# A change to a kernel

A Trainium2 kernel in raw Bass. Each change is traced through the code before it is run; then its result is given, and at the end why.

## The inputs

From the reference program:

~~~python
kernel_name = 'mk_seq_preln_d1_jaxref_r4_5a07e1'
~~~

The reference program's inputs, by name, type and shape:

~~~text
L0_attn_x: float32 [8, 1024, 256]
L0_attn_W_q: float32 [256, 256]
L0_attn_W_k: float32 [256, 256]
L0_attn_W_v: float32 [256, 256]
L0_attn_W_o: float32 [256, 256]
L0_attn_log_c: float32 []
L0_attn_beta: float32 []
L0_attn_attention_bias: float32 []
L0_ffn_kernel: bfloat16 [256, 256]
L0_ffn_input_scale: float32 [1]
L0_ffn_kernel_scale: float32 [1]
L0_ffn_bias: bfloat16 [256]
~~~

## The kernel

This version passes the check below. Parts that the changes do not touch are left out, as marked.

~~~python
import math
from contextlib import ExitStack
import concourse.bass as bass
from concourse import mybir
ALU = mybir.AluOpType
ACT = mybir.ActivationFunctionType
AX = mybir.AxisListType
F32 = mybir.dt.float32
BF16 = mybir.dt.bfloat16
I32 = mybir.dt.int32
P = 128
ACT_SET = "natural_log_exp_and_others"
# ... lines 13 to 17 left out
B, S, D = 8, 1024, 256
H, DH = 16, 16
HG, HPG = 4, 4
GT = 4
GTOK = GT * P
NG = B * S // GTOK
KT = S // P
RD = 18
RU = 19
HB = 32
NS = 16
VW = DH + NS
PW = 2 * DH + NS
STEPS = HG * KT
N = NG * STEPS
UNIT = 4
RING = 4
# ... lines 35 to 62 stand in the diff
               + [("R", 0, i, bank) for i, bank in ((5, 6), (1, 7), (6, 6), (2, 7), (7, 6), (3, 7))])
FIRST_PLACE = {(kind, n, i): j for j, (kind, n, i, bank) in enumerate(FIRST_FILLS)}
class Shared:
    pass
class Steps:
    def __init__(self, eng, sem, start):
        self.eng, self.sem, self.start, self.n = eng, sem, start, 0
    def __call__(self, ins):
        ins.then_inc(self.sem, 1)
        self.n += 1
        self.eng.wait_ge(self.sem, self.start + self.n)
    def mark(self, ins):
        ins.then_inc(self.sem, 1)
        self.n += 1
    def settle(self):
        self.eng.wait_ge(self.sem, self.start + self.n)
# ... lines 79 to 85 left out
def _sb(nc, ctx, name, shape, dt=F32):
    return ctx.enter_context(nc.sbuf_tensor(name, shape, dt))
def _sem(nc, ctx, name):
    return ctx.enter_context(nc.semaphore(name))
def setup_stage(nc, ctx, g, scratch, kraw, kval, ktmp, ktmp2):
# ... lines 91 to 97 left out
    v_steps, to_act, to_dve, g_steps, const_rdy = (
        _sem(nc, ctx, n) for n in ("v_steps", "to_act", "to_dve", "g_steps", "const_rdy"))
    own = {}
    def sync(sp):
        for k, w in enumerate((g.W_q, g.W_k, g.W_v, g.W_o)):
            sp.dma_start(wraw[:, k], w.rearrange("(c p) d -> p c d", p=P)).then_inc(w_in, 16)
        for k, a in enumerate((g.log_c, g.beta, g.attention_bias, g.input_scale, g.kernel_scale)):
            sp.dma_start(srow[0:1, k:k + 1], a.rearrange("(a n) -> a n", a=1)).then_inc(s_in, 16)
        sp.dma_start(brow, g.ffn_bias.rearrange("(a n) -> a n", a=1)).then_inc(s_in, 16)
    def sync_kernel(sp):
        sp.dma_start(kraw, g.ffn_w.rearrange("(c p) d -> p c d", p=P)).then_inc(k_in, 16)
    def pool_first(pool):
        step = Steps(pool, g_steps, 0)
# ... lines 111 to 152 left out
    def vector(v):
        step = Steps(v, v_steps, 0)
        v.wait_ge(sc_ps, 2)
        step(v.tensor_copy(t[:, 0:5], g.ps[:, 0, 0:5]))
        step.mark(v.tensor_copy(g.bias_b[:, :], g.ps[:, 1, 0:D]))
        step(v.tensor_scalar(t[:, 20:22], t[:, 0:2], -1.0, None, ALU.mult))
        v.tensor_tensor(t[:, 6:8], t[:, 0:2], t[:, 20:22], ALU.min).then_inc(to_act, 1)
        step(v.tensor_scalar(t[:, 22:24], t[:, 0:2], 0.0, None, ALU.max))
        v.wait_ge(to_dve, 2)
        v.tensor_tensor(g.sc[:, 0:2], t[:, 22:24], t[:, 10:12], ALU.add).then_inc(to_act, 1)
        v.wait_ge(to_act, 2)
        v.wait_ge(to_dve, 4)
        step(v.reciprocal(t[:, 24:25], t[:, 13:14]))
        step(v.tensor_scalar(t[:, 25:26], t[:, 24:25], g.C_SP, t[:, 13:14], ALU.mult, ALU.add))
        step(v.tensor_scalar(g.SQC, t[:, 25:26], 0.5, None, ALU.mult))
        step(v.reciprocal(g.ISQC, g.SQC))
        step(v.tensor_scalar(g.NEGB, g.C_BP, g.ISQC, -1.0, ALU.mult, ALU.mult))
        step(v.tensor_scalar(g.M2SC, g.SQC, -2.0, None, ALU.mult))
        step(v.tensor_scalar(t[:, 19:20], t[:, 2:3], -1.0, None, ALU.mult))
        step(v.tensor_tensor(t[:, 18:19], t[:, 19:20], t[:, 19:20], ALU.subtract))
        step(v.tensor_scalar(t[:, 14:15], g.ISQC, -EPS, None, ALU.add))
        v.tensor_scalar(t[:, 15:16], t[:, 14:15], g.SQC, None, ALU.mult).then_inc(to_act, 1)
        v.wait_ge(to_dve, 7)
        step(v.tensor_tensor(t[:, 26:27], t[:, 16:17], t[:, 17:18], ALU.subtract))
        step(v.tensor_scalar(g.ZS, t[:, 26:27], g.ISQC, 0.5, ALU.mult, ALU.mult))
        step(v.reciprocal(g.INV_SIN, t[:, 3:4]))
        step(v.reciprocal(g.INV_SK, t[:, 4:5]))
        step(v.tensor_scalar(g.S_OUT, t[:, 3:4], t[:, 4:5], None, ALU.mult))
        v.sem_inc(const_rdy, 1)
        own["v"] = step.n
    def vector_kernel(v):
        step = Steps(v, v_steps, own["v"])
# ... lines 185 to 203 left out
def newton(v, step, x, y, t, times):
    for _ in range(times):
        step(v.tensor_tensor(t, y, y, ALU.mult))
        step(v.scalar_tensor_tensor(t, t, -0.5, x, ALU.mult, ALU.mult))
        step(v.scalar_tensor_tensor(y, t, 1.5, y, ALU.add, ALU.mult))
# ... lines 209 to 217 left out
def at(table, slot, half):
    return [key for key, where in table.items() if where == (slot, half) or (half, where) == (1, (slot, BOTH))]
def begun(table, slot):
    return [key for key, where in table.items() if where == (slot, BOTH)]
def halves(part, items):
    items = list(items)
    return items if part is None else items[:len(items) // 2] if part == 0 else items[len(items) // 2:]
def project_stage(nc, ctx, g, a, uses):
# ... lines 226 to 231 left out
    qkv = sb("qkv", [P, GT, 3 * H, DH])
    sqr = sb("sqr", [P, 3 * D])
    ss, y, y2 = (sb(n, [P, GT, 3 * H]) for n in ("ss", "y", "y2"))
    nrm, e, rp, tn, tt, f, a4 = (sb(n, [P, GT, 2 * H]) for n in ("nrm", "e", "rp", "tn", "tt", "f", "a4"))
    vg = sb("vg", [P, GT, H])
    rows = sb("rows", [P, 2, GT, H, HB])
    amax = sb("amax", [P, 2 * H])
    amax_r = sb("amax_r", [2 * H, 1])
    amx = sb("amx", [1, 2, 2 * H])
    prod = sb("prod", [1, 3, H])
# ... lines 242 to 250 stand in the diff
    def qkv_of(n):
# ... lines 252 to 258 stand in the diff
        pool.wait_ge(xn_rdy, 1)
        step(pool.memset(rows[:, :, :, :, DH:], 0.0))
        step(pool.memset(a.vals[:, :, :, :, DH:VW], 0.0))
        step(pool.memset(rows[:, 0, :, :, 16:17], 1.0))
        step(pool.memset(rows[:, 1, :, :, 17:18], -1.0))
        setup.await_eab(pool)
        for kt in range(KT):
            for half in range(2):
                ones = a.vals[half * 64:half * 64 + 64, :, kt, :, DH + 2 * kt + half]
                step(pool.tensor_scalar(ones, ones, g.EAB[half * 64:half * 64 + 64], None, ALU.add))
        assert step.n == ZEROED
    ZEROED = 4 + NS
    def sync(sp, n, k):
# ... lines 272 to 278 stand in the diff
            if n == 0:
                sp.wait_ge(p_copied, len(FIRST_FILLS))
            else:
                sp.wait_ge(a.b7_copied, uses.after(("R", n, 3 if n == 1 else 7)))
            sp.dma_start(g.q_d[b, :, :, toks], a.q_T[:, n % 3]).then_inc(a.stored, 16)
            sp.dma_start(g.k_d[b, :, :, toks], a.k_T[:, b % 2, :, toks]).then_inc(a.stored, 16)
            sp.wait_ge(v_rdy, 2 * n + 2)
            sp.dma_start(g.v_d[b, :, kts, :], a.vals[:, b % 2, kts].rearrange("p k c r -> p k (c r)")).then_inc(
                a.stored, 16)
            sp.wait_ge(rows_rdy, 2 * n + 2)
            sp.dma_start(g.rk_d[b, :, :, kts], a.rk[:, b % 2, :, kts]).then_inc(a.stored, 16)
    def first_sync(sp, which):
        if which == 0:
            sp.dma_start(xt[:, :, :], g.x_g[0]).then_inc(x_in, 16)
        elif which == 1:
            sp.dma_start(a.x1[:, :, :], g.x_g[1]).then_inc(x1_in, 16)
        else:
            sp.wait_ge(p_filled, FIRST_PLACE["X", 0, 1] + 1)
            sp.dma_start(xt[:, :, :], g.x_g[2]).then_inc(x_in, 16)
    def fill(pe, n, key, bank, part=None):
        kind, i = key
        if kind == "X":
            for t in halves(part, range(GT)):
                ins = pe.transpose(bank[:, t * P:(t + 1) * P], x_of(n)[:, t, i * P:(i + 1) * P], g.ident[:, :])
        elif kind == "M":
# ... lines 304 to 307 left out
        elif kind == "R":
            qk, hg = i // HG, i % HG
# ... lines 310 to 317 left out
            pe.wait_ge(amax_r_rdy, n + 1)
            ins = pe.transpose(bank[0:1, 0:2 * H], amax_r[:, :], g.ident[0:2 * H, 0:2 * H])
        return ins
    def tensor(pe, n, key, part=None):
        kind, i = key
        if part != 1:
            if uses.before((kind, n, i)):
                pe.wait_ge(a.b7_copied, uses.before((kind, n, i)))
            else:
                pe.wait_ge(p_copied, len(FIRST_FILLS))
# ... lines 328 to 334 stand in the diff
    def first_tensor(pe, j):
        kind, n, i, bank = FIRST_FILLS[j]
        emptied = [k + 1 for k in range(j) if FIRST_FILLS[k][3] == bank]
        if kind == "M":
            emptied.append(FIRST_PLACE["X", n, 1] + 1)
        if emptied:
            pe.wait_ge(p_copied, max(emptied))
        if kind == "X":
            pe.wait_ge(xn_rdy, n + 1)
        if kind == "R":
            pe.wait_ge(rows_rdy, 2 * n + 2 - i // HG)
        fill(pe, n, (kind, i), g.ps[:, bank, :]).then_inc(p_filled, 1)
    def first_largest(pe, i):
        if i == 0:
            pe.wait_ge(p_copied, FIRST_PLACE["M", 1, 7] + 1)
        fill(pe, 0, ("A", i), g.ps[:, 6 + i, :]).then_inc(a_filled, 1)
# ... lines 351 to 353 left out
    def first_scalar(act, j):
        kind, n, i, bank = FIRST_FILLS[j]
        src = g.ps[:, bank, :]
        act.wait_ge(p_filled, j + 1)
        if kind == "X":
            act.activation(xnT[:, i, :], src, ACT.Copy).then_inc(p_copied, 1)
        elif kind == "M":
            t, half = i // 2, i % 2
            act.activation(qkv_of(n)[:, t, 24 * half:24 * (half + 1), :].rearrange("p h d -> p (h d)"),
                           src[:, 0:384], ACT.Copy).then_inc(p_copied, 1)
            if half == 1:
                act.wait_ge(p_copied, j + 1)
                if n == 1:
                    act.wait_ge(reduced, t + 1)
                act.activation(squares(t), qkv_of(n)[:, t].rearrange("p h d -> p (h d)"), ACT.Square).then_inc(squared, 1)
        else:
            qk, hg = i // HG, i % HG
            dst = a.k_T[:, 0, hg, 0:GTOK] if qk else a.q_T[:, 0, hg, :]
            act.activation(dst, src, ACT.Copy).then_inc(p_copied, 1)
    def copy(v, n, key):
# ... lines 374 to 378 left out
        else:
            bank = g.ps[:, 6 + i, :]
            v.wait_ge(a_filled, i + 1)
        if kind == "X":
            v.tensor_copy(xnT[:, i, :], bank).then_inc(a.b7_copied, 1)
        elif kind == "M":
# ... lines 385 to 387 left out
        elif kind == "R":
            qk, hg = i // HG, i % HG
# ... lines 390 to 396 left out
        elif i == 0:
            v.tensor_reduce(amax_r[:, :], bank[0:2 * H, 0:P], AX.X, ALU.max).then_inc(amax_r_rdy, 1)
# ... lines 399 to 401 left out
        else:
            pairs = ((0, 0),) if u == 0 else ((0, 1), (1, 0), (1, 1))
            step = Steps(v, o_steps, 14 * b + 4 * u)
# ... lines 405 to 408 left out
                step.mark(v.tensor_tensor(prod[:, j, :], amx[:, uq, 0:H], amx[:, uk, H:], ALU.mult))
            step.settle()
            for j, (uq, uk) in enumerate(pairs):
                step.mark(v.tensor_reduce(prod[:, j, 0:HG], prod[:, j, :].rearrange("p (g h) -> p g h", g=HG), AX.X,
                                          ALU.max))
            step.settle()
            for j, (uq, uk) in enumerate(pairs):
                o = ((2 * b + uq) * 2 + uk) * HG
                step.mark(v.tensor_scalar(a.opens[:, o:o + HG], prod[:, j, 0:HG], EPS, None, ALU.is_gt))
            step.settle()
# ... lines 419 to 425 stand in the diff
        for t in range(GT):
            v.wait_ge(squared, GT * n + t + 1)
            v.tensor_reduce(ss[:, t, :], squares(t).rearrange("p (h d) -> p h d", d=DH), AX.X, ALU.add).then_inc(
# ... lines 429 to 439 stand in the diff
            v.wait_ge(p_filled, len(FIRST_FILLS))
        vector(v, n, 23, step)
        scale_rows(v, n, (1, 0) if n == 0 else (1,))
    def scale_rows(v, n, which):
        for qk in which:
            v.tensor_tensor(rows[:, qk, :, :, 0:DH], qkv_of(n)[:, :, qk * H:(qk + 1) * H, :],
                            f[:, :, qk * H:(qk + 1) * H].unsqueeze(3).broadcast_to([P, GT, H, DH]),
                            ALU.mult).then_inc(rows_rdy, 1)
    def vector(v, n, k, first=None):
        b, u = n // 2, n % 2
        step = first or Steps(v, d_steps, PER * (n - 2) + sum(count for slot, count in OWN.items() if slot < k))
        xt, qkv = x_of(n), qkv_of(n)
        yqk, ssqk = y[:, :, 0:2 * H], ss[:, :, 0:2 * H]
        if k == 0:
            if n == 1:
                v.wait_ge(x1_in, 16)
# ... lines 456 to 459 left out
            step.settle()
            for t in range(GT):
                step.mark(v.bn_aggr(mv[:, t, :], stats[:, t, :]))
            step.settle()
            step(v.tensor_scalar(veps[:, :], mv[:, :, 1], EPS, None, ALU.add))
        if k == 1:
            root_guess(v, step, veps[:, :], rstd[:, :])
            newton(v, step, veps[:, :], rstd[:, :], rtmp[:, :], 3)
        if k == 2:
            for t in range(GT):
# ... lines 470 to 490 stand in the diff
                v.wait_ge(a.pv_done, 2 * STEPS * (b - 1))
                v.wait_ge(a.stored, 64 * n)
            for odd in range(2):
                v.tensor_tensor(a.vals[:, b % 2, u * GT:(u + 1) * GT, :, VW * odd:VW * odd + DH],
                                qkv[:, :, 2 * H + odd::2, :],
                                vg[:, :, odd::2].unsqueeze(3).broadcast_to([P, GT, H // 2, DH]),
                                ALU.mult).then_inc(v_rdy, 1)
        if k == 21:
            v.wait_ge(e_rdy, n + 1)
            step(v.tensor_scalar(rp[:, :, :], e[:, :, :], 1.0, None, ALU.add))
# ... lines 501 to 505 left out
        if k == 22:
            step.mark(v.tensor_tensor(tt[:, :, :], tn[:, :, :], tn[:, :, :], ALU.mult))
            step.mark(v.tensor_tensor(f[:, :, 0:H], tn[:, :, 0:H], yqk[:, :, 0:H], ALU.mult))
            step.mark(v.scalar_tensor_tensor(f[:, :, H:], tn[:, :, H:], 2.0, yqk[:, :, H:], ALU.mult, ALU.mult))
            step(v.tensor_scalar(a4[:, :, :], a4[:, :, :], 4.0, A_FLOOR, ALU.mult, ALU.max))
            step(v.reciprocal(rp[:, :, :], a4[:, :, :]))
        if k == 23:
            if n >= 4:
                v.wait_ge(a.stored, 64 * n)
            step.mark(v.tensor_copy(rows[:, 0, :, :, 17], tt[:, :, 0:H]))
            step.mark(v.tensor_copy(rows[:, 0, :, :, 18], rp[:, :, 0:H]))
# ... lines 517 to 525 stand in the diff
    p.first_scalar, p.first_vector, p.p_steps, p.scale_rows = first_scalar, first_vector, p_steps, scale_rows
    p.v_rdy, p.p_copied = v_rdy, p_copied
    return p
def finish_stage(nc, ctx, g, prefix, on, b7_filled, b7_copied, uses):
    def sb(name, shape, dt=F32):
        return _sb(nc, ctx, prefix + name, shape, dt)
    xt = sb("xt", [P, GT, D])
    sq = sb("osq", [P, GT, H, DH])
    ss, y, y2 = (sb("o" + n, [P, GT, H]) for n in ("ss", "y", "y2"))
    ocT = sb("ocT", [P, 2, GTOK])
    x1 = sb("x1", [P, GT, D])
    stats, mv = sb("stats", [P, GT, 6]), sb("mv", [P, GT, 2])
    veps, rstd, rtmp, rmax = (sb(n, [P, GT]) for n in ("veps", "rstd", "rtmp", "rmax"))
    xb, xq = sb("xb", [P, GT, D], BF16), sb("xq", [P, GT, D], BF16)
    scaled = sq
    xqT, yb = xb[:, :, :].rearrange("p t d -> p (t d)").rearrange("p (c n) -> p c n", c=2), xq
    vf, sp1, sp2 = xt[:, :, :].rearrange("p t d -> p (t d)"), sq[:, :, :, :].rearrange("p t h d -> p (t h d)"), \
        ocT[:, :, :].rearrange("p c n -> p (c n)")
# ... lines 544 to 557 stand in the diff
        kind, i = key
        bank = g.ps[:, 7, :]
        if part != 1:
            if uses.before((kind, n, i)):
                pe.wait_ge(b7_copied, uses.before((kind, n, i)))
            if kind == "T" and i == 0:
                pe.wait_ge(oc_rdy, n + 1)
            if kind == "Q":
                pe.wait_ge(xq_rdy, n + 1)
        if kind == "T":
            for t in halves(part, range(GT)):
# ... lines 569 to 607 left out
                            ALU.mult).then_inc(b7_copied, 1)
    def vector(v, n, k, on_rdy=None):
        step = Steps(v, steps_v, PER * n + sum(count for slot, count in OWN.items() if slot < k))
        if k == 3:
            if on_rdy is not None:
                v.wait_ge(*on_rdy)
            step(v.tensor_tensor(sq[:, :, :, :], on[:, :, :, :], on[:, :, :, :], ALU.mult))
        if k == 4:
            step(v.tensor_reduce(ss[:, :, :], sq[:, :, :, :], AX.X, ALU.add))
            step(v.tensor_scalar(ss[:, :, :], ss[:, :, :], EPS * EPS, None, ALU.max))
        if k == 6:
# ... lines 619 to 625 stand in the diff
                            ALU.mult).then_inc(oc_rdy, 1)
        if k == 21:
            v.wait_ge(b7_copied, uses.after(("W", n, 1)))
            for t in range(GT):
                step.mark(v.bn_stats(stats[:, t, :], x1[:, t, :]))
            step.settle()
            for t in range(GT):
                step.mark(v.bn_aggr(mv[:, t, :], stats[:, t, :]))
            step.settle()
            step(v.tensor_scalar(veps[:, :], mv[:, :, 1], EPS, None, ALU.add))
        if k == 22:
            root_guess(v, step, veps[:, :], rstd[:, :])
            newton(v, step, veps[:, :], rstd[:, :], rtmp[:, :], 3)
        if k == 23:
            for t in range(GT):
                step.mark(v.tensor_scalar(xb[:, t, :], x1[:, t, :], mv[:, t, 0:1], rstd[:, t:t + 1],
                                          ALU.subtract, ALU.mult))
            step.settle()
        if k == 24:
            step(v.tensor_scalar(vf, xb[:, :, :].rearrange("p t d -> p (t d)"), g.INV_SIN, None, ALU.mult))
            step(v.tensor_scalar(sp1.bitcast(I32), vf.bitcast(I32), 0x7F800000, None, ALU.bitwise_and))
        if k == 25:
            step(v.tensor_scalar(sp1, sp1, 2.0 ** -6, 1.5 * 2.0 ** 20, ALU.max, ALU.mult))
# ... lines 649 to 658 stand in the diff
            for t in range(GT):
                ins = v.scalar_tensor_tensor(x1[:, t, :], yb[:, t, :], rmax[:, t:t + 1], x1[:, t, :],
                                             ALU.add, ALU.add)
            ins.then_inc(res_rdy, 1)
        assert step.n == OWN.get(k, 0), (k, step.n)
    (l_steps, l_scaled, l_filled, l_act, l_vec) = (
        _sem(nc, ctx, prefix + "last_" + n) for n in ("steps", "scaled", "filled", "act", "vec"))
    LAST_OWN = {27: 1, 28: 2, 29: 7, 30: 4}
    LAST = NG - 1
    def last_early(v, k):
        step = Steps(v, l_steps, sum(count for slot, count in LAST_OWN.items() if slot < k))
# ... lines 670 to 672 left out
        assert step.n == LAST_OWN.get(k, 0), (k, step.n)
    def last_heads(v, step, hs, pieces):
        count = hs.stop - hs.start
        if 27 in pieces:
            step(v.tensor_tensor(sq[:, :, hs, :], on[:, :, hs, :], on[:, :, hs, :], ALU.mult))
        if 28 in pieces:
            step(v.tensor_reduce(ss[:, :, hs], sq[:, :, hs, :], AX.X, ALU.add))
            step(v.tensor_scalar(ss[:, :, hs], ss[:, :, hs], EPS * EPS, None, ALU.max))
        if 29 in pieces:
            root_guess(v, step, ss[:, :, hs], y[:, :, hs])
            newton(v, step, ss[:, :, hs], y[:, :, hs], y2[:, :, hs], 2)
        if 30 in pieces:
            newton(v, step, ss[:, :, hs], y[:, :, hs], y2[:, :, hs], 1)
            step(v.tensor_scalar(y[:, :, hs], y[:, :, hs], g.ZS, 1.0, ALU.mult, ALU.min))
        if 31 in pieces:
            v.tensor_tensor(scaled[:, :, hs, :], on[:, :, hs, :],
                            y[:, :, hs].unsqueeze(3).broadcast_to([P, GT, count, DH]), ALU.mult).then_inc(l_scaled, 1)
# ... lines 690 to 743 left out
    def last_vector(v, largest_weight, general_flag):
        step = Steps(v, l_steps, sum(LAST_OWN.values()))
# ... lines 746 to 761 left out
        newton(v, step, veps[:, :], rstd[:, :], rtmp[:, :], 3)
# ... lines 763 to 771 left out
        step(v.tensor_reduce(rmax[:, :], xt[:, :, :], AX.X, ALU.max, apply_absolute_value=True))
# ... lines 773 to 791 left out
def emit_layer(nc, g):
    with ExitStack() as ctx:
# ... lines 794 to 796 left out
        a.q_T = sb("q_T", [P, 3, HG, GTOK])
        a.k_T = sb("k_T", [P, 2, HG, S])
        a.vals = sb("vals", [P, 2, KT, H // 2, PW])
        a.rk = sb("rk", [P, 2, H, KT])
        a.opens = sb("opens", [1, NG * 2 * HG], I32)
# ... lines 802 to 806 left out
        cm = sb("cm", [P, NG * HG])
# ... lines 808 to 817 left out
        def in_step(G, s, half):
            found = []
            if s % KT == SUM_STEPS % KT and half == 0:
                x = HG * G + (s - SUM_STEPS) // KT
                if 0 <= x < NG * HG and G < NG:
                    found.append(("S", x // HG, x % HG))
            found += [(kind, n, i) for n, k in finished(G, s) for kind, i in at(finish_uses(n), k, half)]
            found += [(kind, n, i) for n, k in projected(G, s) for kind, i in at(project_uses(n), k, half)]
            if G == 0:
                found += [(kind, 1, i) for kind, i in at(FIRST_USES, s, half)]
            return found
        def projected(G, s):
            slots = [(2, k) for k in ([], [], [0, 1], [2, 3])[s]] if G == 0 and s < 4 else [(2, STEPS * G + s)]
            slots += [(n, STEPS * (G + 2 - n) + s + EARLY) for n in range(3, NG)]
            return [(n, k) for n, k in slots if 0 <= k < PROJECT_SLOTS]
        def project_uses(n):
            return SECOND_USES if n == 2 else PROJECT_USES
        def finished(G, s):
            slots = [(n, STEPS * (G - 1 - n) + s) for n in range(LAST - 1)]
            slots += [(LAST - 1, k) for k in SHORT_SLOTS.get(s, (s,)) if G == LAST]
            return [(n, k) for n, k in slots if 0 <= k < FINISH_SLOTS]
# ... lines 839 to 842 left out
        for n in range(N):
            first_use[n] = len(uses.place)
            for half in range(2):
                for key in in_step(n // STEPS, n % STEPS, half):
                    uses.add(key)
        uses.add(("S", LAST, HG - 1))
        project = project_stage(nc, ctx, g, a, uses)
# ... lines 850 to 863 left out
        def opened(n):
            G, hg, kt = split(n)
            return (G * 2 + kt // UNIT) * HG + hg
# ... lines 867 to 873 left out
        with nc.Block() as block:
            @block.sync
            def _(sp):
                def load_rq(x):
                    G, hg = x // HG, x % HG
                    b, u = G // 2, G % 2
                    if hg == 0:
                        sp.wait_ge(a.stored, 64 * (G + 1))
                    if x:
                        sp.wait_ge(m_rdy, KT * x)
                        sp.wait_ge(rqb_in, 16 * x)
                    rq = g.q_d[b, RU - 1::HB, hg, u * GTOK:(u + 1) * GTOK]
                    sp.dma_start(rqb[:, :, :], rq.unsqueeze(0).broadcast_to([P, HPG, GTOK])).then_inc(rqb_in, 16)
                project.first_sync(sp, 0)
                setup.sync(sp)
                project.first_sync(sp, 1)
                setup.sync_kernel(sp)
                project.first_sync(sp, 2)
                project.sync(sp, 0, 34)
                load_rq(0)
                for n in range(N):
                    G, s = n // STEPS, n % STEPS
                    if n % KT == UNIT and n + KT < N:
                        load_rq(n // KT + 1)
                    if n == 21:
                        project.sync(sp, 1, 34)
                    if n == N - 3:
                        finish.sync(sp, LAST, 2)
                    for m, k in finished(G, s):
                        finish.sync(sp, m, k)
                    for m, k in projected(G, s):
                        project.sync(sp, m, k)
                finish.last_sync(sp, await_flag)
                sp.wait_ge(a.stored, 64 * NG)
            @block.gpsimd
            def _(pool):
                setup.pool_first(pool)
                project.pool_zero(pool, setup)
            @block.tensor
            def _(pe):
                def turned(n, i):
                    if n == 0:
                        pe.wait_ge(project.p_copied, FIRST_PLACE["R", n, i] + 1)
                    else:
                        pe.wait_ge(a.b7_copied, uses.after(("R", n, i)))
                def distances(n, second):
# ... lines 920 to 923 left out
                    if not second:
                        turned(G, hg)
                        turned(2 * b + kt // 4, HG + hg)
# ... lines 927 to 936 left out
                def values(n):
# ... lines 938 to 940 left out
                    pe.wait_ge(project.v_rdy, 2 * (2 * b + kt // 4 + 1))
                    if n == 0:
                        pe.wait_ge(project.p_copied, FIRST_PLACE["R", 0, 7] + 1)
# ... lines 944 to 949 left out
                def turn_sums(G, hg):
                    x = HG * G + hg
# ... lines 952 to 956 left out
                def use(kind, n, i, part=None):
# ... lines 958 to 961 left out
                    else:
                        project.tensor(pe, n, (kind, i), part)
# ... lines 964 to 970 left out
                for j, (kind, n, i, bank) in enumerate(FIRST_FILLS):
                    if (kind, n, i) == ("M", 0, 0):
                        setup.await_weights(pe)
                    if (kind, n, i) == ("R", 0, 4):
                        project.first_largest(pe, 0)
                    project.first_tensor(pe, j)
                    if (kind, n, i) == ("R", 0, 0):
                        project.first_largest(pe, 1)
# ... lines 979 to 981 left out
                        project.await_largest(pe)
                for n in range(N):
                    G, s = n // STEPS, n % STEPS
                    if n + 1 < N:
                        distances(n + 1, 1)
                    if n != 2:
                        distances(n + 2, 0)
                    both = [(kind, m, i) for m, k in projected(G, s) for kind, i in begun(project_uses(m), k)]
                    both += [(kind, m, i) for m, k in finished(G, s) for kind, i in begun(finish_uses(m), k)]
                    if G == 0:
                        both += [(kind, 1, i) for kind, i in begun(FIRST_USES, s)]
                    for key in in_step(G, s, 0):
                        use(*key)
                    if n == 2:
# ... lines 996 to 1002 stand in the diff
                        pe.wait_ge(project.p_copied, len(FIRST_FILLS))
                        keep_busy_again(7, 5)
                    if n >= 1:
                        values(n - 1)
                    for key in in_step(G, s, 1):
                        use(*key, 1 if key in both else None)
                    if unused:
                        keep_busy(first_use[n])
                values(N - 1)
                use("S", LAST, HG - 1)
# ... lines 1013 to 1019 left out
            def _(act):
                act.preload_act_table_set(ACT_SET)
                exponent = act.alloc_register("exponent")
                def first_copies(kinds, n, numbers):
                    for j, (kind, m, i, bank) in enumerate(FIRST_FILLS):
                        if kind in kinds and m == n and i in numbers:
                            project.first_scalar(act, j)
                def other_copies():
                    first_copies("R", 0, (1, 2, 3, 5, 6, 7))
# ... lines 1029 to 1033 left out
                        act.wait_ge(d_rdy, n + 1)
                        if n >= RING:
                            act.wait_ge(pv_done, n - RING + 1)
                        act.activation(U[:, n % RING].rearrange("p b n -> p (b n)"), chunk(n), ACT.Ln,
                                       scale=-2.0 / EPS, bias=1.0).then_inc(freed, 1)
                def power(n, *logs):
                    for done in logs:
                        act.wait_ge(done, n + 1)
                    act.activation(U[:, n % RING], U[:, n % RING], ACT.Exp, scale=exponent).then_inc(exp_done, 1)
                def unit(n0, is_open):
                    if is_open and n0:
# ... lines 1045 to 1051 stand in the diff
                            power(n - 1, ln_open)
                        log(n, is_open)
                        if not is_open and n > n0:
# ... lines 1055 to 1061 stand in the diff
                            act.sem_inc(ln_open, UNIT)
                        for m, k in projected(G, s):
                            project.scalar(act, m, k)
                setup.scalar_weights(act)
                first_copies("X", 0, range(2))
                setup.scalar_constants(act)
# ... lines 1068 to 1074 stand in the diff
                act.reg_load(exponent, g.NEGB[0:1, :].bitcast(I32))
                first_copies("R", 0, (4, 0))
                for n0 in range(0, N, UNIT):
                    o = opened(n0)
                    act.wait_ge(a.open_rdy, flags_of(n0))
                    hold(act, passed_act)
                    is_open = act.value_load(a.opens[0:1, o:o + 1], min_val=0, max_val=1)
                    with act.If(is_open > 0):
                        unit(n0, True)
                    with act.Else():
# ... lines 1085 to 1089 left out
            def _(v):
                first = Steps(v, project.p_steps, 0)
                first.mark(v.memset(ones_c[:, :], 1.0))
# ... lines 1093 to 1106 left out
                def copy_sums(x):
                    v.wait_ge(pv_done, KT * (x + 1))
                    if x >= 1:
                        v.wait_ge(a.b7_filled, uses.after(("S", (x - 1) // HG, (x - 1) % HG)))
                    v.tensor_copy(OTs[:, :], g.ps[:, 6, :]).then_inc(ot_done, 1)
                def normalise(G, hg):
                    x = HG * G + hg
                    step = Steps(v, sum_steps, 2 * x)
# ... lines 1115 to 1117 left out
                    step(v.tensor_reduce(den[:, :].rearrange("p (a b) -> p a b", b=2), sums, AX.X, ALU.add))
# ... lines 1119 to 1128 left out
                def copy(kind, n, i):
# ... lines 1130 to 1133 left out
                    else:
                        project.copy(v, n, (kind, i))
                def unit(n0, is_open):
                    for n in range(n0, n0 + UNIT):
# ... lines 1138 to 1141 left out
                        for key in in_step(G, s, 0):
                            copy(*key)
                        for key in in_step(G, s, 1):
# ... lines 1145 to 1149 left out
                        for m, k in projected(G, s):
                            project.vector(v, m, k)
                        if G == LAST:
                            finish.last_early(v, s)
                        if n == QUERY_STEP:
                            project.scale_rows(v, 1, (0,))
                        if n == KERNEL_STEP:
                            setup.vector_kernel(v)
                for k in range(3):
                    project.vector(v, 0, k, first)
                setup.vector(v)
                for k in range(3):
                    project.vector(v, 1, k, first)
                project.first_vector(v, 0, first)
                for i in range(2):
                    project.copy(v, 0, ("A", i))
                project.first_vector(v, 1, first)
# ... lines 1167 to 1179 left out
                def largest_weight():
                    v.wait_ge(past_rdy, 1)
                    v.tensor_scalar(red[:, 1:2], g.NEGB, -EXPONENT_MAX / THETA_MAX, None, ALU.is_lt).then_inc(max_steps, 1)
                    v.tensor_reduce(red[:, 0:1], cm[:, :], AX.X, ALU.max).then_inc(max_steps, 1)
# ... lines 1184 to 1190 left out
                copy_sums(NG * HG - 1)
                normalise(LAST, HG - 1)
                finish.last_vector(v, largest_weight, general_flag)
                await_flag(v, "vector")
def finish_again(nc, ctx, g):
# ... lines 1196 to 1198 left out
    for n in range(NG):
        for k in range(FINISH_SLOTS):
# ... lines 1201 to 1204 left out
    def sync(sp, n):
        if n >= 1:
            sp.wait_ge(finish.oc_rdy, n)
        sp.dma_start(on[:, :, :, :].rearrange("p t h d -> p t (h d)"),
                     g.o_d[n // 2, (n % 2) * GT:(n % 2 + 1) * GT].rearrange("t p f -> p t f")).then_inc(o_in, 16)
        for k in range(FINISH_SLOTS):
            finish.sync(sp, n, k)
    def tensor(pe, n):
        for k in range(FINISH_SLOTS):
# ... lines 1214 to 1216 left out
    def vector(v, n):
        for k in range(FINISH_SLOTS):
            for half in range(2):
                for key in at(FINISH_USES, k, half):
                    finish.copy(v, n, key)
            finish.vector(v, n, k, (o_in, 16 * (n + 1)))
    return finish, sync, tensor, vector
def emit_general(nc, g):
    with ExitStack() as ctx:
# ... lines 1226 to 1231 left out
        X, Z, T = sb("X", [P, S]), sb("Z", [P, S]), sb("T", [P, S])
# ... lines 1233 to 1239 left out
        def steps(eng, name, body, stored=None, ahead=None, again=None):
            with eng.If(g.needed[name] > 0):
                if ahead is not None:
                    ahead()
                with eng.Fori(0, B) as b:
                    with eng.Fori(0, HG) as hg:
                        with eng.Fori(0, HPG // 2) as c:
                            with eng.Fori(0, 2) as odd:
                                with eng.Fori(0, KT) as t:
                                    body(b, hg, c, odd, t, (((b * HG + hg) * 2 + c) * 2 + odd) * KT + t)
# ... lines 1250 to 1256 left out
        with nc.Block() as block:
# ... lines 1258 to 1299 left out
            def _(act):
                def ahead():
                    act.preload_act_table_set(ACT_SET)
                def body(b, hg, c, odd, t, n):
# ... lines 1304 to 1308 left out
                    act.activation(X[:, :], T[:, :], ACT.Ln).then_inc(a_rdy, 1)
                    act.wait_ge(v_rdy, 8 * n + 6)
                    act.wait_ge(a_rdy, 3 * n + 2)
                    act.activation(Z[:, :], X[:, :], ACT.Exp, scale=g.NEGB, bias=shift[:, :]).then_inc(a_rdy, 1)
                steps(act, "scalar", body, ahead=ahead)
            @block.vector
            def _(v):
# ... lines 1316 to 1321 left out
                def body(b, hg, c, odd, t, n):
                    step = Steps(v, gv, 7 * n)
# ... lines 1324 to 1333 left out
                    step(v.tensor_scalar(X[:, :], T[:, :], -2.0, 1.0, ALU.mult, ALU.add))
                    v.tensor_scalar(X[:, :], X[:, :], 1.0 + EPS, None, ALU.max).then_inc(v_rdy, 1)
                    v.wait_ge(v_rdy, 8 * n + 3)
                    step(v.tensor_scalar(T[:, :], X[:, :], -1.0, None, ALU.add))
                    v.scalar_tensor_tensor(Z[:, :], X[:, :], 1.0, T[:, :], ALU.add, ALU.mult).then_inc(v_rdy, 1)
                    v.wait_ge(a_rdy, 3 * n + 1)
                    v.tensor_tensor(T[:, :], X[:, :], Z[:, :], ALU.add).then_inc(v_rdy, 1)
                    v.wait_ge(a_rdy, 3 * n + 2)
                    step(v.tensor_reduce(least[:, :], X[:, :], AX.X, ALU.min))
# ... lines 1343 to 1351 left out
def layer_kernel(nc, x, W_q, W_k, W_v, W_o, log_c, beta, attention_bias, ffn_w, input_scale, kernel_scale,
                 ffn_bias, out):
    assert tuple(x.shape) == (B, S, D)
# ... lines 1355 to 1359 left out
    g.q_d = nc.dram_tensor("q_scratch", [B, P, HG, S], F32, kind="Internal").ap()
    g.k_d = nc.dram_tensor("k_scratch", [B, P, HG, S], F32, kind="Internal").ap()
# ... lines 1362 to 1400 left out
~~~

## The check

Each version is built for the chip and then run in the instruction-level simulator with its race detector on. The run must end, and the outputs must be finite and agree with the reference within bounds. A version can fail by a data race, a semaphore race, a deadlock, NaN or inf, wrong values, a read of memory that it has not written, or a refusal by the build. The simulator fills memory that was never written with NaN and refuses most reads of bytes that still belong to an earlier tile.

## Change 1, to the kernel above

~~~diff
--- before.py
+++ after.py
@@ -35,28 +35,29 @@
 FLT_MAX = 3.4028234e38
 BOTH = 2
 EARLY = 4
-PROJECT_SLOTS = 35
-FINISH_SLOTS = 34
-PROJECT_USES = {("X", 0): (4, BOTH), ("X", 1): (5, BOTH),
-                ("M", 0): (7, BOTH), ("M", 1): (8, BOTH), ("M", 2): (9, BOTH), ("M", 3): (10, BOTH),
-                ("M", 4): (12, BOTH), ("M", 5): (13, BOTH), ("M", 6): (15, BOTH), ("M", 7): (16, BOTH),
-                ("R", 0): (25, BOTH), ("R", 1): (26, BOTH), ("R", 2): (27, 0), ("A", 0): (27, 1),
-                ("R", 3): (28, BOTH), ("R", 4): (29, BOTH), ("R", 5): (31, 0), ("A", 1): (31, 1),
-                ("R", 6): (32, BOTH), ("R", 7): (33, BOTH)}
+PROJECT_SLOTS = 37
+FINISH_SLOTS = 35
+PROJECT_USES = {("X", 0): (4, 0), ("X", 1): (4, 1),
+                ("M", 0): (5, BOTH), ("M", 1): (7, BOTH), ("M", 2): (8, BOTH), ("M", 3): (10, BOTH),
+                ("M", 4): (11, BOTH), ("M", 5): (13, BOTH), ("M", 6): (15, BOTH), ("M", 7): (16, BOTH),
+                ("R", 0): (25, BOTH), ("R", 1): (26, BOTH), ("R", 2): (27, BOTH), ("R", 3): (28, BOTH),
+                ("R", 4): (29, BOTH), ("A", 0): (30, 1), ("R", 5): (31, BOTH), ("R", 6): (32, BOTH),
+                ("R", 7): (33, BOTH), ("A", 1): (34, 1)}
 TOLD = 12
 FINISH_USES = {("T", 0): (13, BOTH), ("T", 1): (14, BOTH), ("W", 0): (15, BOTH), ("W", 1): (17, BOTH),
                ("Q", 0): (30, BOTH), ("Y", 0): (31, 0), ("Y", 1): (31, 1)}
 SHORT_USES = dict(FINISH_USES)
 SHORT_USES.update({("Q", 0): (28, BOTH), ("Y", 0): (30, 0), ("Y", 1): (30, 1)})
-BARE = 7
-SHORT_SLOTS = {23: (23, 24), 24: (25, 26), 25: (27, 28), 26: (29,), 27: (30, 31), 28: (32,), 29: (33,), 30: (), 31: ()}
+BARE = (5, 8, 16)
+SHORT_SLOTS = {23: (23, 24), 24: (25, 26), 25: (27, 28), 26: (29,), 27: (30, 31, 32), 28: (33,), 29: (34,), 30: (), 31: ()}
 SUM_STEPS = 10
 FIRST_USES = {("A", 0): (2, 0), ("R", 4): (2, 0), ("A", 1): (2, 0), ("R", 5): (3, BOTH), ("R", 6): (6, BOTH),
-              ("R", 7): (11, BOTH), ("R", 0): (14, BOTH), ("R", 1): (17, BOTH), ("R", 2): (19, BOTH),
+              ("R", 7): (12, BOTH), ("R", 0): (14, BOTH), ("R", 1): (17, BOTH), ("R", 2): (19, BOTH),
               ("R", 3): (20, BOTH)}
 SECOND_USES = dict(PROJECT_USES)
-SECOND_USES.update({("R", 0): (25, BOTH), ("R", 1): (26, BOTH), ("R", 2): (27, 0), ("A", 0): (27, 1), ("R", 3): (28, 0),
-                    ("R", 4): (28, 1), ("R", 5): (29, BOTH), ("R", 6): (30, 0), ("A", 1): (30, 1), ("R", 7): (31, BOTH)})
+SECOND_USES.update({("M", 3): (9, BOTH), ("R", 0): (25, BOTH), ("R", 1): (26, BOTH), ("R", 2): (27, 0), ("A", 0): (27, 1),
+                    ("R", 3): (28, 0), ("R", 4): (28, 1), ("R", 5): (29, BOTH), ("R", 6): (30, 0), ("A", 1): (30, 1),
+                    ("R", 7): (31, BOTH)})
 FIRST_FILLS = ([("X", 0, 0, 6), ("X", 0, 1, 7)] + [("M", 0, i, (2, 3, 4, 5, 6, 7, 2, 3)[i]) for i in range(8)]
                + [("X", 1, 0, 4), ("X", 1, 1, 5)] + [("M", 1, i, (6, 7, 2, 3, 4, 5, 6, 7)[i]) for i in range(8)]
                + [("R", 0, 4, 4), ("R", 0, 0, 5)]
@@ -242,9 +243,9 @@
     (x_in, xn_rdy, n_rdy, e_rdy, v_rdy, rows_rdy, amax_rdy, amax_r_rdy, d_steps, o_steps) = (
         _sem(nc, ctx, "pr_" + n) for n in (
             "x_in", "xn", "n", "e", "v_rdy", "rows", "amax", "amax_r", "v_steps", "open_steps"))
-    (x1_in, p_filled, p_copied, a_filled, squared, reduced, p_steps, zeroed) = (
+    (x1_in, p_filled, p_copied, a_filled, squared, reduced, p_steps, zeroed, g_steps) = (
         _sem(nc, ctx, "pr_" + n) for n in (
-            "x1_in", "p_filled", "p_copied", "a_filled", "squared", "reduced", "p_steps", "zeroed"))
+            "x1_in", "p_filled", "p_copied", "a_filled", "squared", "reduced", "p_steps", "zeroed", "g_steps"))
     qkv1 = a.k_T[:, 1].rearrange("p g s -> p (g s)")[:, 0:GT * 3 * D].rearrange("p (t h d) -> p t h d", t=GT, d=DH)
     def x_of(n):
         return a.x1 if n == 1 else xt
@@ -252,7 +253,7 @@
         return qkv1 if n == 1 else qkv
     def squares(t):
         return a.q_T[:, 1 + t // 2].rearrange("p g s -> p (g s)")[:, (t % 2) * GTOK * 2:(t % 2) * GTOK * 2 + 3 * D]
-    OWN = {0: 9, 1: 10, 9: 2, 11: 2, 14: 2, 17: 3, 18: 4, 19: 6, 20: 2, 21: 6, 22: 5, 23: 4}
+    OWN = {0: 9, 1: 10, 9: 2, 12: 2, 13: 2, 16: 3, 17: 4, 18: 3, 19: 3, 21: 6, 22: 5, 23: 4}
     PER = sum(OWN.values())
     def pool_zero(pool, setup):
         step = Steps(pool, zeroed, 0)
@@ -272,7 +273,7 @@
         if k == 6 and n + 1 < NG:
             sp.wait_ge(a.b7_filled, uses.after(("X", n, 1)))
             sp.dma_start(xt[:, :, :], g.x_g[n + 1]).then_inc(x_in, 16)
-        if k == 34:
+        if k == 36:
             b, u = n // 2, n % 2
             toks = slice(u * GTOK, (u + 1) * GTOK)
             kts = slice(u * GT, (u + 1) * GT)
@@ -328,7 +329,7 @@
             if kind == "X" and i == 0:
                 pe.wait_ge(xn_rdy, n + 1)
             if kind == "R" and i % HG == 0:
-                pe.wait_ge(rows_rdy, 2 * n + 2 - i // HG)
+                pe.wait_ge(rows_rdy, 2 * n + (1 + i // HG if n >= 2 else 2 - i // HG))
         ins = fill(pe, n, key, g.ps[:, 7, :], part)
         if part != 0:
             ins.then_inc(a.b7_filled, 1)
@@ -419,7 +420,7 @@
             assert step.n == (4 if u == 0 else 10)
             v.sem_inc(a.open_rdy, 1)
     def scalar(act, n, k):
-        if k == 21:
+        if k == 20:
             act.wait_ge(n_rdy, n + 1)
             act.activation(e[:, :, :], nrm[:, :, :], ACT.Exp, scale=g.M2SC).then_inc(e_rdy, 1)
     def first_vector(v, n, step):
@@ -429,11 +430,10 @@
                 reduced, 1)
         v.wait_ge(reduced, GT * n + GT)
         step(v.tensor_scalar(ss[:, :, :], ss[:, :, :], EPS * EPS, None, ALU.max))
-        vector(v, n, 18, step)
-        vector(v, n, 19, step)
-        if n == 0:
-            v.wait_ge(zeroed, ZEROED)
-        vector(v, n, 20, step)
+        for k in (17, 18, 19, 35):
+            if k == 35 and n == 0:
+                v.wait_ge(zeroed, ZEROED)
+            vector(v, n, k, step)
         vector(v, n, 21, step)
         vector(v, n, 22, step)
         if n == 1:
@@ -470,21 +470,24 @@
                 ins = v.tensor_scalar(xt[:, t, :], xt[:, t, :], mv[:, t, 0:1], rstd[:, t:t + 1],
                                       ALU.subtract, ALU.mult)
             ins.then_inc(xn_rdy, 1)
-        if k in (9, 11, 14, 17):
-            t = {9: 0, 11: 1, 14: 2, 17: 3}[k]
+        if k in (9, 12, 13, 16):
+            t = {9: 0, 12: 1, 13: 2, 16: 3}[k]
             v.wait_ge(a.b7_copied, uses.after(("M", n, 2 * t + 1)))
             src = qkv[:, t].rearrange("p h d -> p (h d)")
             step(v.tensor_tensor(sqr[:, :], src, src, ALU.mult))
             step(v.tensor_reduce(ss[:, t, :], sqr[:, :].rearrange("p (h d) -> p h d", d=DH), AX.X, ALU.add))
             if t == GT - 1:
                 step(v.tensor_scalar(ss[:, :, :], ss[:, :, :], EPS * EPS, None, ALU.max))
-        if k == 18:
+        if k == 17:
             root_guess(v, step, ss[:, :, :], y[:, :, :])
             newton(v, step, ss[:, :, :], y[:, :, :], y2[:, :, :], 1)
+        if k == 18:
+            newton(v, step, ss[:, :, :], y[:, :, :], y2[:, :, :], 1)
         if k == 19:
-            newton(v, step, ss[:, :, :], y[:, :, :], y2[:, :, :], 2)
+            newton(v, step, ss[:, :, :], y[:, :, :], y2[:, :, :], 1)
             v.tensor_tensor(nrm[:, :, :], ssqk, yqk, ALU.mult).then_inc(n_rdy, 1)
-        if k == 20:
+        if k == 35:
+            step = first or Steps(v, g_steps, 2 * (n - 2))
             step(v.tensor_scalar(vg[:, :, :], y[:, :, 2 * H:], g.ZS, 1.0, ALU.mult, ALU.min))
             step(v.tensor_scalar(vg[:, :, :], vg[:, :, :], g.EAB, None, ALU.mult))
             if b >= 2:
@@ -517,9 +520,11 @@
             step.mark(v.tensor_copy(a.rk[:, b % 2, :, u * GT:(u + 1) * GT], rp[:, :, H:].rearrange("p t h -> p h t")))
             step.mark(v.tensor_scalar(rows[:, 1, :, :, 16], tt[:, :, H:], -1.0, None, ALU.mult))
             v.tensor_reduce(amax[:, :], a4[:, :, :].rearrange("p t h -> p h t"), AX.X, ALU.max).then_inc(amax_rdy, 1)
+            if n >= 2:
+                scale_rows(v, n, (0,))
         if k == 24:
-            scale_rows(v, n, (1, 0))
-        assert first or step.n == OWN.get(k, 0), (k, step.n)
+            scale_rows(v, n, (1,))
+        assert first or k == 35 or step.n == OWN.get(k, 0), (k, step.n)
     p = Shared()
     p.pool_zero, p.sync, p.tensor, p.copy, p.scalar, p.vector = pool_zero, sync, tensor, copy, scalar, vector
     p.first_sync, p.first_tensor, p.first_largest, p.await_largest = first_sync, first_tensor, first_largest, await_largest
@@ -544,14 +549,14 @@
     (f_in, oc_rdy, xq_rdy, yb_rdy, res_rdy, res_out, steps_v) = (_sem(nc, ctx, prefix + n) for n in (
         "in", "oc", "xq", "yb", "res", "out", "steps_v"))
     psb = g.ps[:, 7, :].bitcast(BF16)
-    OWN = {3: 1, 4: 2, 6: 11, 21: 9, 22: 10, 23: 4, 24: 2, 25: 2, 28: 2, 32: 1}
+    OWN = {3: 1, 4: 2, 6: 11, 21: 9, 22: 10, 23: 4, 24: 2, 25: 2, 27: 2, 33: 1}
     PER = sum(OWN.values())
     def sync(sp, n, k):
         if k == 2:
             if n >= 1:
-                sp.wait_ge(steps_v, PER * (n - 1) + sum(count for slot, count in OWN.items() if slot <= 28))
+                sp.wait_ge(steps_v, PER * (n - 1) + sum(count for slot, count in OWN.items() if slot <= 27))
             sp.dma_start(xt[:, :, :], g.x_g[n]).then_inc(f_in, 16)
-        if k == 33:
+        if k == 34:
             sp.wait_ge(res_rdy, n + 1)
             sp.dma_start(g.out_g[n], x1[:, :, :]).then_inc(res_out, 16)
     def tensor(pe, n, key, part=None):
@@ -619,7 +624,7 @@
             root_guess(v, step, ss[:, :, :], y[:, :, :])
             newton(v, step, ss[:, :, :], y[:, :, :], y2[:, :, :], 3)
             step(v.tensor_scalar(y[:, :, :], y[:, :, :], g.ZS, 1.0, ALU.mult, ALU.min))
-        if k == 8:
+        if k == 7:
             v.tensor_tensor(scaled[:, :, :, :].rearrange("p t h d -> p (t h) d"),
                             on[:, :, :, :].rearrange("p t h d -> p (t h) d"),
                             y[:, :, :].rearrange("p t h -> p (t h)").unsqueeze(2).broadcast_to([P, GT * H, DH]),
@@ -649,10 +654,10 @@
             step(v.tensor_tensor(sp2, vf, sp1, ALU.add))
         if k == 26:
             v.tensor_tensor(xq[:, :, :].rearrange("p t d -> p (t d)"), sp2, sp1, ALU.subtract).then_inc(xq_rdy, 1)
-        if k == 28:
+        if k == 27:
             step(v.tensor_reduce(rmax[:, :], xt[:, :, :], AX.X, ALU.max, apply_absolute_value=True))
             step(v.tensor_scalar(rmax[:, :], rmax[:, :], FLT_MAX / 464.001, 0.0, ALU.mult, ALU.mult))
-        if k == 32:
+        if k == 33:
             v.wait_ge(b7_copied, uses.after(("Y", n, 1)))
             step(v.tensor_tensor(yb[:, :, :], yb[:, :, :], g.bias_b[:, :].unsqueeze(1).broadcast_to([P, GT, D]),
                                  ALU.add))
@@ -996,7 +1001,7 @@
                         distances(n + 2, 0)
                     for key in both:
                         use(*key, 0)
-                    unused = n > 2 and s != BARE and not in_step(G, s, 0) + in_step(G, s, 1)
+                    unused = n > 2 and s not in BARE and not in_step(G, s, 0) + in_step(G, s, 1)
                     if unused:
                         keep_busy(first_use[n])
                     if n == 0:
@@ -1045,7 +1050,7 @@
                         power(n0 - 1, freed, ln_open)
                     if is_open and n0 == 0:
                         other_copies()
-                        project.scalar(act, 1, 21)
+                        project.scalar(act, 1, 20)
                     for n in range(n0, n0 + UNIT):
                         G, s = n // STEPS, n % STEPS
                         if is_open and n > n0:
@@ -1055,7 +1060,7 @@
                             power(n - 1, freed)
                         if not is_open and n == 0:
                             other_copies()
-                            project.scalar(act, 1, 21)
+                            project.scalar(act, 1, 20)
                         if not is_open and n == n0:
                             if n0:
                                 power(n0 - 1, freed, ln_open)
@@ -1068,7 +1073,7 @@
                 first_copies("M", 0, range(8))
                 first_copies("X", 1, range(2))
                 first_copies("M", 1, range(2))
-                project.scalar(act, 0, 21)
+                project.scalar(act, 0, 20)
                 first_copies("M", 1, range(2, 8))
                 setup.await_constants(act)
                 act.activation(past[:, :], g.NEGB, ACT.Exp, scale=math.log(2.0 * U_EXACT + 1.0)).then_inc(past_rdy, 1)
~~~

### Trace

1. Hunks in order.
 - Tables: `PROJECT_SLOTS` 35 to 37, `FINISH_SLOTS` 34 to 35. The bank-7 uses of X, M, R and A move (X both in slot 4, M from slot 5). `BARE` becomes a tuple, `SHORT_SLOTS` is re-cut, and `FIRST_USES` and `SECOND_USES` are edited.
 - A new semaphore `g_steps` in the project stage, and `OWN` re-keyed.
 - The store of q, k, v and rk moves from `k == 34` to `36`.
 - The `rows_rdy` wait of R takes a new order for n >= 2.
 - The Exp into `e` moves from slot 21 to 20, with three call sites.
 - `first_vector` runs 17, 18, 19, 35.
 - Squares move to 9, 12, 13, 16 and the root to 17 to 19. The making of `a.vals` moves from slot 20 to 35.
 - `scale_rows` of q moves into slot 23, with k left in slot 24.
 - Finish: `scaled` 8 to 7, `rmax` 28 to 27, the residual 32 to 33, the output store 33 to 34.
 - `keep_busy` uses `s not in BARE`.

2. Slot placement, by hand. `projected` gives group 2 the slot `STEPS * G + s` with STEPS = 32, after the special cases of s < 4 in G = 0. For n >= 3 it is `STEPS * (G + 2 - n) + s + 4`. Group 2: k = 20 at G = 0, s = 20; k = 35 at G = 1, s = 3; k = 36 at G = 1, s = 4. Group 3: k = 0..3 at G = 0, s = 28..31; k = 4 at G = 1, s = 0; k = 35 at G = 1, s = 31; k = 36 at G = 2, s = 0. The early shift of 4 applies to groups from 3 on only, so groups 2 and 3 overlap by four slots more than later pairs do.

3. Semaphore `g_steps`. `step = first or Steps(v, g_steps, 2 * (n - 2))` with two steps: group 2 counts 0 to 2, group 3 counts 2 to 4, group 7 counts 10 to 12. Groups 0 and 1 use `first`. The name carries the prefix "pr_", so it differs from the setup's "g_steps". `d_steps` no longer counts the vals piece; the keys of `OWN` match the printed pieces (17: 1 + 3 = 4 if `root_guess` takes one step, 18: 3, 19: 3, 16: 3). `root_guess` is in lines left out, but the old sum at slot 18 was the same 4.

4. Does the Exp still meet its partners? `n_rdy` is raised at slot 19 on Vector, `project.scalar` waits for it at 20, and `e_rdy` is awaited at 21. Groups 0 and 1 call `scalar(act, ..., 20)` by hand. Order kept, no cycle.

5. R and `rows_rdy`. For group 2, slot 23 raises it to 2n + 1 = 5 after the q rows, slot 24 to 6 after the k rows. R0 waits for `2 * 2 + 1 + 0` = 5 and R4 for 6. Group 1 makes k first, then q, and keeps `2 - i // HG`. Both agree with the writers.

6. Stores and waits on them. Slot 36 waits for `v_rdy` 2n + 2. Group 2's vals come at G = 1, s = 3 and its store at s = 4. `load_rq(8)` at n = 60 (G = 1, s = 28) waits for `a.stored` 192, which groups 0 to 2 reach. Group 3's store is at G = 2, s = 0, and `load_rq(12)` at n = 92 waits for 256. Group 4's slot 23 at G = 2, s = 19 also waits for 256, which does not depend on itself. Its slot 35 waits for `pv_done` 64, the pairs of G = 0 and 1. No cycle is found here.

7. Who may overwrite what the late slot 35 reads? It reads `y[:, :, 2 * H:]` and `qkv[:, :, 2 * H + odd::2, :]`. For `y`: group 3 writes `y` first at slot 17, G = 1, s = 13, after group 2's read at s = 3. Group 4 does so at G = 2, s = 13, after group 3's read at G = 1, s = 31. `y` is safe.

8. For `qkv`: `return qkv1 if n == 1 else qkv`, so groups 2 and 3 share one buffer. The new table has `("M", 0): (5, BOTH)` and `("M", 1): (7, BOTH)`. For group 3, slot 5 is G = 1, s = 1 and slot 7 is G = 1, s = 3. By the pattern `qkv_of(n)[:, t, 24 * half:24 * (half + 1), :]` printed in `first_scalar`, and by the wait `uses.after(("M", n, 2 * t + 1))` before `src = qkv[:, t]`, M0 carries heads 0 to 23 of t = 0 and M1 heads 24 to 47. M0 does not touch the value heads 32 to 47; M1 covers all sixteen. The copy's own three lines are left out, yet slot 9 has no other source for `qkv`.

9. Is M1's copy of group 3 before or after group 2's slot 35, as both fall in G = 1, s = 3? `at` returns a BOTH use in half 1. The Vector `unit` runs `for key in in_step(G, s, 0)`, then `for key in in_step(G, s, 1):` and only later `for m, k in projected(G, s): project.vector(v, m, k)`. The loop body of half 1 lies at line 1145, left out, but it stands ahead of the projected loop. The copy comes first. The Tensor engine fills M1 in the same step without waiting for group 2's vals: `tensor` waits for the previous bank-7 copy, which is no obstacle. Nothing printed delays the overwrite.

10. The result: `a.vals[:, 1, 0:4, ...]` for batch 1 takes, at t = 0, values of group 3's first 128 tokens, scaled by `vg` of group 2. In the earlier version slot 20 of group 2 ran at G = 0, s = 20, long before. For groups 3 to 6, the next group's M1 is at G = n - 1, s = 3, after slot 35 at G = n - 2, s = 31. Only group 2 is hit.

11. Would this show as a race instead? Copy and read are both on Vector. The Trainium skill's Vector page says a same-engine read after write needs a semaphore or an intervening instruction. Between them stand two `vg` steps, each awaited to completion, and ScalarE/VectorE queues are strict FIFO. The accesses are ordered, in the wrong order.

12. Finish: slot 27's `rmax` precedes the `steps_v` count of slots <= 27 that guards `xt`; `SHORT_SLOTS` still runs 33 before 34. `scaled` at 7 follows the `y` of slot 6. These close.

13. Forecast: the certain fault is group 2's value heads being replaced for 128 of 1024 keys of batch 1. All data are initialised and finite, so the run should end with attention outputs of batch 1 off. The residue of doubt is the left-out copy lines and the width of the bounds.

Verdict before the run: it gives wrong values (chance of passing: 12 in 100).

### Result

The version deadlocked.

~~~text
DeadlockException: Deadlock detected!
simulate(): machine quiescent with 22 timeline(s) still parked — deadlock:
  core 0 I-11080: parked on SemWait { wait: SyncWait { sync_type: semaphore, id: 100, ant_name: Some("at_d_rdy"), wait_mode: sem_ge_imm, wait_value: Some(33), wait_reg: None }, receive_overhead_ns: 4 }
  core 0 I-1290: parked on SemWait { wait: SyncWait { sync_type: semaphore, id: 108, ant_name: Some("at_b7_copied"), wait_mode: sem_ge_imm, wait_value: Some(30), wait_reg: None }, receive_overhead_ns: 29 }
  core 0 I-18765: parked on SemWait { wait: SyncWait { sync_type: semaphore, id: 119, ant_name: Some("pr_x_in"), wait_mode: sem_ge_imm, wait_value: Some(48), wait_reg: None }, receive_overhead_ns: 7 }
[cut]
~~~

## Trying a fix

`pr_x_in` >= 48 is the wait for group 3's input: 16 for group 0, 16 for group 2, and 16 from slot 6 of group 2. SP never reaches that slot. The change moved the store to `if k == 36:`, but `project.sync(sp, 0, 34)` and `project.sync(sp, 1, 34)` stayed and now do nothing, so `load_rq(0)` waits for `a.stored` 64 forever; its own line likely stands in the cut part. `at_b7_copied` 30 fits R6 of group 2 after 29 copies, and `at_d_rdy` 33 Scalar's pair 32. Both calls need slot 36. Steps 8 to 10 name a separate slot slip: group 3's M1 likely overwrites the value heads before slot 35 of group 2. Only group 2 needs an earlier slot; 34, at G = 1, s = 2, precedes M1.

~~~diff
--- before.py
+++ after.py
@@ -487,5 +487,5 @@
             newton(v, step, ss[:, :, :], y[:, :, :], y2[:, :, :], 1)
             v.tensor_tensor(nrm[:, :, :], ssqk, yqk, ALU.mult).then_inc(n_rdy, 1)
-        if k == 35:
+        if k == (34 if n == 2 else 35):
             step = first or Steps(v, g_steps, 2 * (n - 2))
             step(v.tensor_scalar(vg[:, :, :], y[:, :, 2 * H:], g.ZS, 1.0, ALU.mult, ALU.min))
@@ -525,5 +525,5 @@
         if k == 24:
             scale_rows(v, n, (1,))
-        assert first or k == 35 or step.n == OWN.get(k, 0), (k, step.n)
+        assert first or k == (34 if n == 2 else 35) or step.n == OWN.get(k, 0), (k, step.n)
     p = Shared()
     p.pool_zero, p.sync, p.tensor, p.copy, p.scalar, p.vector = pool_zero, sync, tensor, copy, scalar, vector
@@ -895,5 +895,5 @@
                 setup.sync_kernel(sp)
                 project.first_sync(sp, 2)
-                project.sync(sp, 0, 34)
+                project.sync(sp, 0, 36)
                 load_rq(0)
                 for n in range(N):
@@ -902,5 +902,5 @@
                         load_rq(n // KT + 1)
                     if n == 21:
-                        project.sync(sp, 1, 34)
+                        project.sync(sp, 1, 36)
                     if n == N - 3:
                         finish.sync(sp, LAST, 2)
~~~

Groups 0 and 1 are stored again, so `a.stored` reaches 64 and SP goes on to load group 3. Group 2's values are read before M1 of group 3 lands; M0 touches only heads 0 to 23. `g_steps` still counts 0 to 2 for group 2, and `v_rdy` keeps its order. The deadlock may have hidden further faults of this wide re-slotting, above all in waits on left-out lines tied to old slots, so some doubt remains. Chance of passing: 77 in 100.

The patched version failed with a data race.

~~~text
RaceCondition: Single-core race (core 0)
WRITE(qkv) without proper synchronization with prior op READ(qkv) which is DVE instruction #312, but this WRITE is only synchronized with DVE instructions through #311.
Prior Instruction I-18933 : DVE TensorTensor wait:S[pr_g_steps]>=2 out=[dt.float32@vals_set+3072:[[6144, 128], [48, 32], [1, 16]]] in=[dt.float32@qkv_set+512:[[3072, 128], [768, 4], [32, 8], [1, 16]], dt.float32@vg_set:[[64, 128], [2, 32], [0, 16]]] op=AluOpType.mult  update:S[pr_v_rdy]++1
Current Instruction I-18936 : DVE TensorCopy wait:S[at_b7_filled]>=38 out=[dt.float32@qkv_set+384:[[3072, 128], [1, 384]]] in=[dt.float32@ps_set+3584:[[4096, 128], [1, 384]]]  update:S[at_b7_copied]++1
~~~

### A second try, on top of the first

The deadlock is gone, and the run went past group 2's moved slot, so that cause held; the patch fell short in ordering the move. The READ(qkv) is the second product of slot 34, group 2, heads 33, 35 and on (`qkv_set+512`, wait `pr_g_steps` >= 2). The WRITE is M1 of group 3: output `qkv_set+384`, 384 wide, `at_b7_filled` >= 38, from 33 uses at G = 0, then X0, X1, M0, S, M1. The fill behind it waits only for copy 37, S at s = 2, which Vector issues before slot 34. Program order on Vector does not count as completion, contrary to step 11. The repair must make Vector await both products. Both already raise `v_rdy`, whose total for group n is 2n + 2, so a wait there suffices and covers every group.

~~~diff
--- before.py
+++ after.py
@@ -499,4 +499,5 @@
                                 vg[:, :, odd::2].unsqueeze(3).broadcast_to([P, GT, H // 2, DH]),
                                 ALU.mult).then_inc(v_rdy, 1)
+            v.wait_ge(v_rdy, 2 * n + 2)
         if k == 21:
             v.wait_ge(e_rdy, n + 1)
~~~

The wait stands after the loop over `odd`, so both reads of `qkv` have finished before Vector issues the M1 copy. Only Vector raises `v_rdy`, twice per group in group order, so 2n + 2 is reached without another engine and no cycle or uncounted increment appears. No step count changes. What remains is a possible later fault in the other moved slots, such as finish or the q rows, which this race could have hidden. Chance of passing: 83 in 100.

The patched version passed the check.

The run confirms both 36 calls and, with the wait, slot 34; it did not test the overwriting of the value heads, and no chip ran it. The patch cures. It gives up slot 35 for group 2 and makes Vector pause in every group, though a race showed only there. Correction: "the second product of slot 34" is false; `qkv_set+512` with step 32 is the first, heads 32, 34 and on. "contrary to step 11" is false: that step orders copy before read.

## Why change 1 failed

Deadlock: a wait whose only increments are issued after it on the same queue never ends. The rule comes from the code; before the change, the literal 34 in both hand-written calls selected the store branch. A chip would hang as well (not run); the Trainium skill's hang page names unsatisfiable semaphore waits as a cause.

Race: the race detector takes a Vector write after another Vector instruction's read, for a pair like the one here, as ordered only by something that follows the read's completion. Whether a chip would let this write overtake the read was not run. In change 1 the pair stood the other way round, the copy first, and the awaited `vg` steps lay between the copy and the read. Moving group 2's reads ahead of the copy left no wait between them that shows the reads complete, so the first try's "Group 2's values are read before M1 of group 3 lands" held in program order only. Before the change they ran at G = 0, s = 20, with many awaited steps before that copy. The wait on `v_rdy` supplies the missing completion.

The trace in hindsight. Step 6 went wrong: "`load_rq(8)` at n = 60 ... waits for `a.stored` 192, which groups 0 to 2 reach". It began with a middle wait and took the stores of groups 0 and 1 as given. `projected` yields only groups from 2 on. Step 1 had noted the move to `36`, and step 4 did check the hand-written calls of `project.scalar`. Trying `load_rq(0)` first would have shown it.

Step 13's "the run should end" falls with this. The second fault, steps 8 to 10, stands by the printed order, with the copy's own lines left out; no run showed the wrong values, as the deadlock came first and the first try had already moved the read. The patched version does not have it: group 2's vals are made at G = 1, s = 2 and awaited before the copy at s = 3.

To carry over. When a change renumbers a slot that selects a branch, look up every caller that passes the old number as a literal, above all the prologue calls outside the schedule tables. For each wait on a store's semaphore, start with the first one and name the call that makes its increments. When a read is moved ahead of a write to the same buffer on the same engine, name the wait or the explicit drain that shows the read complete.
